# Double-buffering the per-step fold and count results across two PSUM banks, and reordering the vector engine's step loop

A Trainium2 kernel in raw Bass, reviewed for correctness before it was run.

## The reference

~~~python
import numpy as np
import jax
import jax.numpy as jnp
def _softmax(x, axis=-1):
    return jax.nn.softmax(x, axis=axis)
def _gelu(x):
    return jax.nn.gelu(x, approximate=True)
def _silu(x):
    return jax.nn.silu(x)
def _sigmoid(x):
    return jax.nn.sigmoid(x)
def _layernorm(x, axis=-1, eps=1e-05):
    m = jnp.mean(x, axis=axis, keepdims=True)
    v = jnp.var(x, axis=axis, keepdims=True)
    return (x - m) / jnp.sqrt(v + eps)
def _scatter_add(tgt, idx, src, axis=0):
    return tgt.at[idx].add(src)
def _segment_sum(src, seg, n):
    return jax.ops.segment_sum(src, seg, n)
kernel_name = 'mk_gnn_resnorm_d1_gnn_r8_91923a'
def setup_inputs(seed: int=0):
    np.random.seed(seed)
    _w = jnp.asarray
    def _rec_inputs():
        import jax
        import jax.numpy as jnp
        _gk = jax.random.key(seed)
        x = -0.000202 + 1 * jax.random.normal(jax.random.fold_in(_gk, 1), (12500, 64), jnp.float32)
        _s = jax.random.randint(jax.random.fold_in(_gk, 2), (100000,), 0, 12500, jnp.int32)
        _d = jax.random.randint(jax.random.fold_in(_gk, 3), (100000,), 0, 12500, jnp.int32)
        _loop = jnp.arange(12500, dtype=jnp.int32)
        src = jnp.concatenate([_s, _d, _loop])
        dst = jnp.concatenate([_d, _s, _loop])
        _o = jnp.argsort(dst, stable=True)
        src = src[_o]
        dst = dst[_o]
        edge_attr_16 = 0.000283511 + 1.00007 * jax.random.normal(jax.random.fold_in(_gk, 11), (212500, 16), jnp.float32)
        return (x, src, dst, edge_attr_16)
    x, src, dst, edge_attr_16 = _rec_inputs()
    def _L0_gnn_setup():
        import jax, jax.numpy as jnp
        import numpy as np
        N_NODES = 12500
        N_EDGES = 150000
        HID = 64
        EDGE_DIM = 16
        N_LAYERS = 3
        def _gru_cell(x, h, Wih, Whh, bih, bhh):
            gi = x @ Wih + bih
            gh = h @ Whh + bhh
            gi_r, gi_z, gi_n = jnp.split(gi, 3, axis=-1)
            gh_r, gh_z, gh_n = jnp.split(gh, 3, axis=-1)
            r = jax.nn.sigmoid(gi_r + gh_r)
            z = jax.nn.sigmoid(gi_z + gh_z)
            n = jnp.tanh(gi_n + r * gh_n)
            return (1.0 - z) * n + z * h
        key = jax.random.key(seed)
        ks = jax.random.split(key, 16)
        s = 0.1
        return {'node_features': jax.random.normal(ks[0], (N_NODES, HID), jnp.float32), 'edge_index': jax.random.randint(ks[1], (2, N_EDGES), 0, N_NODES, jnp.int32), 'edge_features': jax.random.normal(ks[2], (N_EDGES, EDGE_DIM), jnp.float32), 'enc_W': jax.random.normal(ks[3], (HID, HID), jnp.float32) * s, 'enc_b': jnp.zeros((HID,), jnp.float32), 'msg_W1': jax.random.normal(ks[4], (N_LAYERS, 2 * HID + EDGE_DIM, HID), jnp.float32) * s, 'msg_b1': jnp.zeros((N_LAYERS, HID), jnp.float32), 'msg_W2': jax.random.normal(ks[5], (N_LAYERS, HID, HID), jnp.float32) * s, 'msg_b2': jnp.zeros((N_LAYERS, HID), jnp.float32), 'gru_Wih': jax.random.normal(ks[6], (N_LAYERS, HID, 3 * HID), jnp.float32) * s, 'gru_Whh': jax.random.normal(ks[7], (N_LAYERS, HID, 3 * HID), jnp.float32) * s, 'gru_bih': jnp.zeros((N_LAYERS, 3 * HID), jnp.float32), 'gru_bhh': jnp.zeros((N_LAYERS, 3 * HID), jnp.float32), 'ro_W1': jax.random.normal(ks[8], (HID, HID), jnp.float32) * s, 'ro_b1': jnp.zeros((HID,), jnp.float32), 'ro_W2': jax.random.normal(ks[9], (HID, HID), jnp.float32) * s, 'ro_b2': jnp.zeros((HID,), jnp.float32)}
    _L0_gnn_all = _L0_gnn_setup()
    _L0_gnn_in = {k: v for k, v in _L0_gnn_all.items() if k in ('enc_W', 'enc_b', 'msg_W1', 'msg_b1', 'msg_W2', 'msg_b2', 'gru_Wih', 'gru_Whh', 'gru_bih', 'gru_bhh', 'ro_W1', 'ro_b1', 'ro_W2', 'ro_b2')}
    del _L0_gnn_all
    return {'x': x, 'src': src, 'dst': dst, 'edge_attr_16': edge_attr_16, 'L0_gnn_enc_W': _L0_gnn_in['enc_W'], 'L0_gnn_enc_b': _L0_gnn_in['enc_b'], 'L0_gnn_msg_W1': _L0_gnn_in['msg_W1'], 'L0_gnn_msg_b1': _L0_gnn_in['msg_b1'], 'L0_gnn_msg_W2': _L0_gnn_in['msg_W2'], 'L0_gnn_msg_b2': _L0_gnn_in['msg_b2'], 'L0_gnn_gru_Wih': _L0_gnn_in['gru_Wih'], 'L0_gnn_gru_Whh': _L0_gnn_in['gru_Whh'], 'L0_gnn_gru_bih': _L0_gnn_in['gru_bih'], 'L0_gnn_gru_bhh': _L0_gnn_in['gru_bhh'], 'L0_gnn_ro_W1': _L0_gnn_in['ro_W1'], 'L0_gnn_ro_b1': _L0_gnn_in['ro_b1'], 'L0_gnn_ro_W2': _L0_gnn_in['ro_W2'], 'L0_gnn_ro_b2': _L0_gnn_in['ro_b2']}
def reference(x, src, dst, edge_attr_16, L0_gnn_enc_W, L0_gnn_enc_b, L0_gnn_msg_W1, L0_gnn_msg_b1, L0_gnn_msg_W2, L0_gnn_msg_b2, L0_gnn_gru_Wih, L0_gnn_gru_Whh, L0_gnn_gru_bih, L0_gnn_gru_bhh, L0_gnn_ro_W1, L0_gnn_ro_b1, L0_gnn_ro_W2, L0_gnn_ro_b2):
    import jax
    import jax.numpy as jnp
    def _L0_gnn_ref(node_features, edge_index, edge_features, enc_W, enc_b, msg_W1, msg_b1, msg_W2, msg_b2, gru_Wih, gru_Whh, gru_bih, gru_bhh, ro_W1, ro_b1, ro_W2, ro_b2):
        import jax, jax.numpy as jnp
        import numpy as np
        N_NODES = 12500
        N_EDGES = 150000
        HID = 64
        EDGE_DIM = 16
        N_LAYERS = 3
        def _gru_cell(x, h, Wih, Whh, bih, bhh):
            gi = x @ Wih + bih
            gh = h @ Whh + bhh
            gi_r, gi_z, gi_n = jnp.split(gi, 3, axis=-1)
            gh_r, gh_z, gh_n = jnp.split(gh, 3, axis=-1)
            r = jax.nn.sigmoid(gi_r + gh_r)
            z = jax.nn.sigmoid(gi_z + gh_z)
            n = jnp.tanh(gi_n + r * gh_n)
            return (1.0 - z) * n + z * h
        src, dst = (edge_index[0], edge_index[1])
        n_nodes = node_features.shape[0]
        h = node_features @ enc_W + enc_b
        for l in range(N_LAYERS):
            cat = jnp.concatenate([h[src], h[dst], edge_features], axis=-1)
            m = jax.nn.relu(cat @ msg_W1[l] + msg_b1[l]) @ msg_W2[l] + msg_b2[l]
            agg = jax.ops.segment_sum(m, dst, num_segments=n_nodes)
            h = _gru_cell(agg, h, gru_Wih[l], gru_Whh[l], gru_bih[l], gru_bhh[l])
        return jax.nn.relu(h @ ro_W1 + ro_b1) @ ro_W2 + ro_b2
    edge_index = jnp.stack([src, dst])
    x = _layernorm(x + _L0_gnn_ref(x, edge_index, edge_attr_16, L0_gnn_enc_W, L0_gnn_enc_b, L0_gnn_msg_W1, L0_gnn_msg_b1, L0_gnn_msg_W2, L0_gnn_msg_b2, L0_gnn_gru_Wih, L0_gnn_gru_Whh, L0_gnn_gru_bih, L0_gnn_gru_bhh, L0_gnn_ro_W1, L0_gnn_ro_b1, L0_gnn_ro_W2, L0_gnn_ro_b2), axis=-1)
    return x
_drawn_inputs = setup_inputs
def setup_inputs(seed=0):
    import zlib
    import numpy as np
    out = dict(_drawn_inputs(seed))
    spreads = {'L0_gnn_enc_b': (0.0, 0.1),
     'L0_gnn_msg_b1': (0.0, 0.1),
     'L0_gnn_msg_b2': (0.0, 0.1),
     'L0_gnn_gru_bih': (0.0, 0.298),
     'L0_gnn_gru_bhh': (0.0, 0.375),
     'L0_gnn_ro_b1': (0.0, 0.1),
     'L0_gnn_ro_b2': (0.0, 0.1)}
    factors = {}
    for name, (base, spread) in spreads.items():
        noise = np.random.default_rng([zlib.crc32(name.encode()), seed]).standard_normal(out[name].shape)
        drawn = base * np.exp(spread * noise) if base else spread * noise
        out[name] = jnp.asarray(drawn.astype(out[name].dtype))
    for name, factor in factors.items():
        out[name] = (out[name] * factor).astype(out[name].dtype)
    return out
~~~

## The kernel before

This version passed the check below.

Parts that the change does not touch are left out, as marked.

~~~python
import concourse.bass as bass
from concourse import mybir
from contextlib import ExitStack
F32 = mybir.dt.float32
BF16 = mybir.dt.bfloat16
I32 = mybir.dt.int32
U32 = mybir.dt.uint32
ALU = mybir.AluOpType
ACT = mybir.ActivationFunctionType
AX = mybir.AxisListType
LAYERS = 3
HID = 64
EDGE_DIM = 16
NODES = 12500
EDGES = 212500
EDGE_TILES = 8
STEP = EDGE_TILES * 128
STEPS = -(-EDGES // STEP)
WINDOW = 96
KEDGE = WINDOW + 1 + EDGE_DIM
GROUP = 4
GROUPS = STEPS // GROUP
BLOCKS = 2
RUN = EDGE_TILES // BLOCKS
PAIR = 2 * HID
HOT = WINDOW + 2
LOADS = 16 * (1 + GROUP)
REACH = 48
AHEAD = 22
ROWS = BLOCKS * REACH
LOOP_STEPS = 8
LOOPS = STEPS // LOOP_STEPS
CHUNK = 468
CPART = CHUNK // 4
CHUNKS = -(-NODES // CHUNK)
LOOPED = CHUNKS - 1
HALF = LOOP_STEPS // 2
NPAD = CHUNKS * CHUNK
NWIN = NPAD + WINDOW
MAX_PASSES = NODES // WINDOW + 1
LAST_NODES = NODES - (CHUNKS - 1) * CHUNK
LAST_PARTS = -(-LAST_NODES // 8) * 2
NLAST = (CHUNKS - 1) * CHUNK + LAST_PARTS * 4
GATHER_SLOTS = LOOP_STEPS
LAST_EDGES = EDGES - (STEPS - 1) * STEP
LAST_TILES = -(-LAST_EDGES // 128)
LAST_ROWS = LAST_EDGES - (LAST_TILES - 1) * 128
assert STEPS == GROUP * GROUPS and LAST_TILES == RUN + 1
SHORT = 16 * (EDGE_TILES - LAST_TILES)
CREDIT = GATHER_SLOTS
ROW_SLOTS = 4
PAIRS = CHUNKS // 2
X_PIECES = [(0, 1), (1, 4), (4, 9), (9, 14)]
ENC_PAIRS = PAIRS + 1
RANGES_AFTER = 10
WEIGHTS = 16
ONES = 6
assert CHUNKS == 2 * PAIRS + 1 and LOOPED == LOOPS
GRU_OPS = 6
NORM_OPS = 9
EPS = 1e-5
def build(nc, io):
    with ExitStack() as ctx:
        def sb(name, shape, dt=F32):
            return ctx.enter_context(nc.sbuf_tensor(name, shape, dt))
        def sem(name):
            return ctx.enter_context(nc.semaphore(name))
        p_tab = [nc.dram_tensor(f"p_tab{l}", [NPAD, HID], F32).ap() for l in range(LAYERS)]
        q_tab = [nc.dram_tensor(f"q_tab{l}", [NWIN, HID], F32).ap() for l in range(LAYERS)]
        rel_tab = nc.dram_tensor("rel_tab", [BLOCKS, STEPS * 128], F32).ap()
# ... lines 71 to 107 left out
        rel = sb("rel", [128, STEPS, EDGE_TILES])
        masks = rel[:].rearrange("p s t -> p (s t)").bitcast(BF16).rearrange("p (b j g) -> p b j g", j=2, g=RUN)
        rel_first = sb("rel_first", [128, STEPS, BLOCKS])
        base_f = base_all[0:1, :]
# ... lines 112 to 123 left out
        apart = sb("apart", [128, 1])
        state = sb("state", [128, NWIN])
        sums = sb("sums", [128, NWIN + 4])
        x_halves = sums[:, 0:ENC_PAIRS * CHUNK]
        idx_all = sb("idx_all", [128, STEPS, EDGE_TILES], U32)
        idx = [sb(f"idx{h}", [128, HALF, EDGE_TILES], U32) for h in range(2)]
        p_src_all = sb("p_src", [128, GATHER_SLOTS, EDGE_TILES, HID])
        p_src = [p_src_all[:, s] for s in range(GATHER_SLOTS)]
        dst_steps = p_src_all[0:STEPS // 2, 0:4].rearrange("p s g f -> p (s g f)").bitcast(I32).rearrange("p (j e) -> p j e", j=2)
        hot_all = [sb(f"hot{s}", [128, GROUP * BLOCKS, HOT]) for s in range(2)]
        hot = [hot_all[s][:].rearrange("p b n -> p (b n)")[:, 0:EDGE_TILES * WINDOW].rearrange("p (g n) -> p g n", n=WINDOW) for s in range(2)]
        hot_ones = [hot_all[s][:].rearrange("p b n -> p (b n)").bitcast(BF16).rearrange("p (b n h) -> p b n h", n=HOT, h=2)[:, :, :, 1] for s in range(2)]
        pick = [sb(f"pick{s}", [128, STEP]) for s in range(2)]
        hot_rows = [pick[s][:, 0:GROUP * 128] for s in range(2)]
        windows_sb = sb("windows_sb", [128, GROUP, BLOCKS * PAIR])
        spare = [pick[s][:, GROUP * 128:STEP] for s in range(2)]
        windows_of = [windows_sb[:, s, :] for s in range(GROUP)] + [
            spare[s // 2][:, s % 2 * BLOCKS * PAIR:(s % 2 + 1) * BLOCKS * PAIR] for s in range(GROUP)]
        hot_t_all = windows_sb[:].rearrange("p s f -> p (s f)").bitcast(BF16)
        hot_t = [hot_t_all[:, s * EDGE_TILES * WINDOW:(s + 1) * EDGE_TILES * WINDOW].rearrange("p (g n) -> p g n", n=WINDOW) for s in range(2)]
        source = sb("source", [128, LAYERS, 2, HID])
        pre_all = sb("pre", [128, 2, EDGE_TILES, HID])
        pre = [pre_all[:, s] for s in range(2)]
        both = pre_all[:].rearrange("p s g f -> p (s g f)")
        first_i = both[0:STEPS // 2, 0:2 * BLOCKS * 128].bitcast(I32)
        first_rel = both[0:STEPS // 2, 2 * BLOCKS * 128:4 * BLOCKS * 128]
        msg = [sb(f"msg{s}", [128, EDGE_TILES, HID + 1]) for s in range(2)]
        attrs = [msg[s][:].rearrange("p g f -> p (g f)")[:, 0:GROUP * 128].rearrange("p (s e) -> p s e", e=128) for s in range(2)]
        run_counts = sb("run_counts", [128, GROUP * BLOCKS * 2])
        folds = sb("folds", [128, BLOCKS, PAIR])
        counts_all = sb("counts", [128, 2 * CHUNK], BF16)
        counts = [counts_all[:, s * GROUP * BLOCKS * 34:(s + 1) * GROUP * BLOCKS * 34].rearrange("p (b c) -> p b c", c=34) for s in range(2)]
        chunk = counts_all[:].bitcast(F32)[:, 0:CHUNK]
        chunk_sum = sb("chunk_sum", [128, CHUNK])
        zr = sb("zr", [128, CHUNK])
        n_hi = sb("n_hi", [128, CHUNK])
        zdiff = sb("zdiff", [128, CHUNK])
        h_next = sb("h_next", [128, CHUNK])
        spots = zdiff[0:STEPS // 2, 0:2 * STEPS].rearrange("p (k s) -> p k s", k=2)
        units = h_next[:, 0:128]
        rn, npre, diff = n_hi[0:HID, :], zdiff[0:HID, :], h_next[0:HID, :]
        stage = sb("stage", [CPART, 2, 4, HID])
        enc_stage = [p_src_all[0:CPART, 4 + 2 * s:6 + 2 * s].rearrange("p a g f -> p (a g f)").rearrange(
            "p (h t j f) -> p h t j f", h=2, t=2, j=4) for s in range(2)]
        hid = sb("hid", [HID + 1, CHUNK])
        x_rows = sb("x_rows", [CPART, 4, HID])
        y = sb("y", [CPART, 4, HID])
        yc = sb("yc", [CPART, 4, HID])
        ysq = sb("ysq", [CPART, 4, HID])
        ysum = sb("ysum", [CPART, 4])
        ymean = sb("ymean", [CPART, 4])
        vsum = sb("vsum", [CPART, 4])
        veps = sb("veps", [CPART, 4])
        sd = sb("sd", [CPART, 4])
        rstd = sb("rstd", [CPART, 4])
        y_out = sb("y_out", [CPART, 4, HID])
        bank = [ctx.enter_context(nc.psum_tensor(f"bank{i}", [128, 512], F32)) for i in range(5)]
        iota_ps = bank[0][:, 0:WINDOW]
        sum_ps = bank[1]
        zr_ps, n_ps, pq_ps = bank[2], bank[3], bank[4]
        work_ps = ctx.enter_context(nc.psum_tensor("work_ps", [128, 3 * EDGE_TILES * HID], F32))
        hott_ps = work_ps[:, EDGE_TILES * HID:2 * EDGE_TILES * HID].bitcast(BF16)
        edge_ps = [work_ps[:, 2 * s * EDGE_TILES * HID:(2 * s + 1) * EDGE_TILES * HID] for s in range(2)]
        pre_ps = [edge_ps[s].rearrange("p (g f) -> p g f", f=HID) for s in range(2)]
        both_ps = [work_ps[:, s * EDGE_TILES * HID:(s + 2) * EDGE_TILES * HID] for s in range(2)]
        low_ps, high_ps = (edge_ps[s][:, 0:STEPS] for s in range(2))
        apart_ps = hott_ps[:].bitcast(F32)[:, 0:1]
        node_ps = [bank[0][:, 0:BLOCKS * PAIR], bank[4][:, 0:BLOCKS * PAIR]]
        fold_ps = sum_ps[:, 0:WINDOW]
        spots_ps = sum_ps[:, 256:256 + HOT]
        row_ps = sum_ps[:, 256 + HOT:257 + HOT]
        count_ps = sum_ps[0:34, 128:128 + WINDOW]
        consts = sem("consts")
        dst_in = sem("dst_in")
        steps_in = sem("steps_in")
        weights_in = sem("weights_in")
        extremes = sem("extremes")
        reduced = sem("reduced")
        ranges_ps = sem("ranges_ps")
        setup = sem("setup")
        vw_ps = sem("vw_ps")
        vw_sb = sem("vw_sb")
        zero_rows = sem("zero_rows")
        zeroed = sem("zeroed")
        cleared = sem("cleared")
        sums_clear = sem("sums_clear")
        state_in = sem("state_in")
        nodes_in = [sem(f"nodes_in{s}") for s in range(2)]
        bias_ready = sem("bias_ready")
        enc_bias_ps = sem("enc_bias_ps")
        enc_bias = sem("enc_bias")
        idx_all_in = sem("idx_all_in")
        first_in = sem("first_in")
# ... lines 217 to 227 left out
        hot_t_made = sem("hot_t_made")
        mixed = sem("mixed")
        with_edge = sem("with_edge")
        joined = sem("joined")
        masked = sem("masked")
        folded = sem("folded")
        spread_out = sem("spread_out")
        kept = sem("kept")
        counted = sem("counted")
        in_psum = sem("in_psum")
# ... lines 238 to 367 left out
        def _(sp):
# ... lines 369 to 426 left out
            def group_inputs(n, g):
                if n >= 2:
                    sp.wait_ge(mixed, GROUP * (n - 1))
                sp.dma_start(attrs[n % 2], io["edge_k"][g].rearrange("q (s p) -> q s p", p=128)).then_inc(edges_in[n % 2], 16)
                wide = GROUP * 128
# ... lines 432 to 434 left out
            def group_windows(l, n, g):
                bases = group_bases(sp, mybir.EngineType.SP, g)
                for j in range(GROUP):
                    here = q_tab[l][bass.ds(bases[j], REACH), :]
                    pairs = bass.AP(here.tensor, here.offset, [[HID, REACH], [1, PAIR]])
                    sp.dma_start(windows_of[GROUP * (n % 2) + j][0:REACH, 0:PAIR], pairs).then_inc(edges_in[n % 2], 16)
            def shift_counts(c):
                sp.wait_ge(kept, last_of(0, c) + 1)
                first = max(c * CHUNK, 1)
                end = c * CHUNK + 4 * parts(c)
                sp.dma_start(state[34:35, first:end], state[33:34, first - 1:end - 1]).then_inc(shifted, 16)
            def chunk_nodes(c):
                if c >= 2:
                    sp.wait_ge(enc_h, c - 1)
                here = slice(c * CHUNK, c * CHUNK + 4 * parts(c))
                sp.dma_start(state[HID:128, here], io["x_t"][:, here]).then_inc(nodes_in[c % 2], 16)
            def fast_rows(c):
                if c:
# ... lines 453 to 483 left out
        def _(pool):
# ... lines 485 to 514 left out
            for n, rows in enumerate(ones):
                if n:
                    pool.wait_ge(cleared, n)
                nc.gpsimd.memset(rows, 1.0).then_inc(cleared, 1)
            nc.gpsimd.memset(state[0:HID, :], 0.0).then_inc(cleared, 1)
            passes, slow = load_flags(pool)
            def lead(l, m, k, g, s):
# ... lines 522 to 556 left out
        def _(pe):
            pe.wait_ge(enc_in, 32)
            nc.tensor.matmul(pq_ps[:, 0:2 * HID], enc_wt[HID:128].rearrange("d h k -> d (h k)"), w1_nodes[HID:128, 0, :],
                             start=True, stop=True).then_inc(w1_ps, 1)
            pe.wait_ge(w1_sb, 1)
            for i in range(ENC_PAIRS):
# ... lines 563 to 565 left out
                if i == RANGES_AFTER:
                    pe.wait_ge(reduced, 1)
                    for k, ps in enumerate((low_ps, high_ps)):
                        nc.tensor.matmul(ps, units[0:STEPS // 2, :], spots[:, k, :], start=True, stop=True)
                    pe.wait_ge(apart_done, 1)
                    nc.tensor.matmul(apart_ps, units, apart[:], start=True, stop=True).then_inc(ranges_ps, 1)
                if i >= 2:
                    pe.wait_ge(enc_staged, i - 1)
                xv = x_halves[:, cols(i)].rearrange("q (p j) -> q j p", j=4)
                for j in range(4):
                    at = j % 2 * 4 * HID
                    last = nc.tensor.matmul(enc_ps_of[i % 2][j // 2][0:CPART, at:at + 4 * HID], xv[:, j, :],
                                            enc_w1[:].rearrange("q h n -> q (h n)"), start=True, stop=True)
                last.then_inc(enc_projected, 1)
            pe.wait_ge(enc_staged, ENC_PAIRS)
            pe.wait_ge(weights_in, 16 * WEIGHTS)
            for l in range(LAYERS):
                if l:
                    pe.wait_ge(vw_sb, l)
                nc.tensor.matmul(zr_ps[:, 0:3 * HID], w2t_b2[:, l, 0:2 * HID], wih[:, l, :], start=True, stop=True)
                nc.tensor.matmul(n_ps[0:HID + 1, 0:3 * HID], w2t_b2[:, l, 2 * HID:], wih[:, l, :], start=True, stop=True).then_inc(vw_ps, 1)
            pe.wait_ge(vw_sb, LAYERS)
            pe.wait_ge(cleared, ONES)
            pe.wait_ge(consts, 2)
            pe.wait_ge(bias_ready, 1)
            for t in range(2):
                last = nc.tensor.matmul(n_ps[0:WINDOW + 1, 0:HID], enc_b_last[HID:128, :], w1_nodes[HID:128, 0, t * HID:(t + 1) * HID],
                                        start=(t == 0), stop=(t == 1))
            last.then_inc(enc_bias_ps, 1)
            pe.wait_ge(enc_bias, 2)
            passes, slow = load_flags(pe)
            def lead(l, m, k, g, s):
# ... lines 598 to 600 left out
                for g in range(EDGE_TILES):
                    last = nc.tensor.transpose(hott_ps[0:WINDOW, g * 128:(g + 1) * 128], hot_t[s][:, g, :], ident[:])
                last.then_inc(flipped, 1)
            def front(l, m, k, g, s):
# ... lines 605 to 608 left out
                for g in range(EDGE_TILES):
                    last = nc.tensor.matmul(pre_ps[s][:, g, :], pick[s][0:KEDGE, g * 128:(g + 1) * 128],
                                            source[0:KEDGE, l, s, :], start=True, stop=True)
                last.then_inc(combined, 1)
            def back(l, m, k, g, s):
# ... lines 614 to 617 left out
                for g in range(EDGE_TILES):
                    last = nc.tensor.matmul(sum_ps[0:HID + 1, 0:WINDOW], msg[s][:, g, :], hot[s][:, g, :],
                                            start=(g == 0), stop=(g == EDGE_TILES - 1))
                last.then_inc(scattered, 1)
            def chunk_begin(l, c):
# ... lines 623 to 626 left out
                if l == 0:
                    settle(pe)
                    nc.tensor.matmul(n_ps[HID:128, 0:w], enc_w[HID:128, :], chunk[HID:128, 0:w],
                                     start=True, stop=True).then_inc(enc_ps, 1)
                    pe.wait_ge(enc_h, c + 1)
                for ps, g in ((zr_ps, 0), (n_ps, 2 * HID)):
                    nc.tensor.matmul(ps[:, 0:w], gate_w[HID:128, l, g:g + 128], chunk[HID:128, 0:w], start=True, stop=False)
            def chunk_stage(l, j, c, last):
                n, w = before(l, c), 4 * parts(c)
                if j == 0:
                    pe.wait_ge(chunk_in, n + 1)
                    for ps, g in ((zr_ps, 0), (n_ps, 2 * HID)):
                        end = nc.tensor.matmul(ps[:, 0:w], sum_w[0:HID + 1, l, g:g + 128], chunk_sum[0:HID + 1, 0:w], start=False, stop=True)
                    end.then_inc(gates_ps, 1)
                if j == 3:
                    pe.wait_ge(gru, GRU_OPS * (n + 1) + 1)
                    if l < LAYERS - 1:
                        pe.wait_ge(staged, n + 1)
                        hn = h_next[:, 0:w].rearrange("q (p j) -> q j p", j=4)
                        for q in range(4):
                            end = nc.tensor.matmul(pq_ps[0:parts(c), q * 128:(q + 1) * 128], hn[HID:128, q, :],
                                                   w1_nodes[HID:128, l + 1, :], start=True, stop=True)
                        end.then_inc(projected, 1)
                    else:
                        settle(pe)
                        nc.tensor.matmul(zr_ps[0:HID, 0:w], ro_w1[HID:128, :], h_next[HID:128, 0:w],
                                         start=True, stop=True).then_inc(hid_ps, 1)
                if j == 4 and l == LAYERS - 1:
                    pe.wait_ge(hid_ready, c + 2)
                    pe.wait_ge(norm, c * NORM_OPS + 1)
                    hv = hid[:, 0:w].rearrange("q (p j) -> q j p", j=4)
                    for q in range(4):
                        end = nc.tensor.matmul(pq_ps[0:parts(c), q * HID:(q + 1) * HID], hv[:, q, :], ro_w2b[:],
                                               start=True, stop=True)
                    end.then_inc(y_ps, 1)
            def mix(k):
                l, m, n, s = k // STEPS, k % STEPS, k // GROUP, k % GROUP
                if s == 0:
                    pe.wait_ge(edges_in[n % 2], LOADS * (n // 2 + 1))
                    pe.wait_ge(ahead_in[n % 2], 16 * GROUP * (n // 2 + 1))
                    pe.wait_ge(hot_t_made, n + 1)
                if m == 0:
                    pe.wait_ge(bias_rows, 48 * (l + 1))
                nc.tensor.matmul(edge_ps[k % 2], attrs[n % 2][:, s, :], w1_edges[:, l, :], start=True, stop=True)
                nc.tensor.matmul(node_ps[k % 2], hot_rows[n % 2][0:ROWS + 1, s * 128:(s + 1) * 128],
                                 windows_of[k % (2 * GROUP)][0:ROWS + 1, :], start=True, stop=True).then_inc(mixed, 1)
            def spread_step(k):
                l, n, s = k // STEPS, k // GROUP, k % GROUP
                pe.wait_ge(folded, k + 1)
                if l == 0:
                    for b in range(BLOCKS):
                        nc.tensor.matmul(count_ps, counts[n % 2][:, s * BLOCKS + b, :], hot_ones[n % 2][:, s * BLOCKS + b, 1:WINDOW + 1],
                                         start=(b == 0), stop=(b == BLOCKS - 1))
                for b in range(BLOCKS):
                    last = nc.tensor.matmul(fold_ps, folds[:, b, :], hot_all[n % 2][:, s * BLOCKS + b, 1:WINDOW + 1],
                                            start=(b == 0), stop=(b == BLOCKS - 1))
                last.then_inc(spread_out, 1)
            def fast_chunk(l, c, j):
                n, w, here = before(l, c), 4 * parts(c), slice(c * CHUNK, c * CHUNK + 4 * parts(c))
                if j == 0:
                    if n:
                        pe.wait_ge(staged, min(n, (LAYERS - 1) * CHUNKS))
                    if l == LAYERS - 1 and c:
                        pe.wait_ge(norm, (c - 1) * NORM_OPS + 4)
                    if l == 0:
                        pe.wait_ge(nodes_in[c % 2], 16 * (c // 2 + 1))
                        nc.tensor.matmul(n_ps[HID:128, 0:w], enc_w[HID:128, :], state[HID:128, here], start=True, stop=True).then_inc(enc_ps, 1)
                        pe.wait_ge(enc_h, c + 1)
                    if l == 0:
                        pe.wait_ge(shifted, 16 * (c + 1))
                    pe.wait_ge(chunk_in, n + 1)
                    for ps, g in ((zr_ps, 0), (n_ps, 2 * HID)):
                        nc.tensor.matmul(ps[:, 0:w], gate_w[:, l, g:g + 128], state[:, here], start=True, stop=False)
                        end = nc.tensor.matmul(ps[:, 0:w], sum_w[:, l, g:g + 128], chunk_sum[:, 0:w], start=False, stop=True)
                    end.then_inc(gates_ps, 1)
                if j == 3:
                    pe.wait_ge(gru, GRU_OPS * (n + 1))
                    if l < LAYERS - 1:
                        hn = state[:, here].rearrange("q (p j) -> q j p", j=4)
                        for q in range(4):
                            end = nc.tensor.matmul(zr_ps[0:parts(c), q * PAIR:(q + 1) * PAIR], hn[HID:128, q, :],
                                                   w1_nodes[HID:128, l + 1, :], start=True, stop=True)
                        end.then_inc(projected, 1)
                    else:
                        nc.tensor.matmul(zr_ps[0:HID, 0:w], ro_w1[HID:128, :], state[HID:128, here],
                                         start=True, stop=True).then_inc(hid_ps, 1)
                if j == 4 and l == LAYERS - 1:
                    pe.wait_ge(hid_ready, c + 1)
                    hv = hid[:, 0:w].rearrange("q (p j) -> q j p", j=4)
                    for q in range(4):
                        end = nc.tensor.matmul(n_ps[0:parts(c), q * HID:(q + 1) * HID], hv[:, q, :], ro_w2b[:],
                                               start=True, stop=True)
                    end.then_inc(y_ps, 1)
# ... lines 720 to 745 left out
        def _(act):
# ... lines 747 to 779 left out
            def chunk_begin(l, c):
# ... lines 781 to 784 left out
                settle(act)
                nc.scalar.copy(chunk[HID:128, 0:w], state[HID:128, bass.ds(c * CHUNK, w)]).then_inc(chunk_h_in, 1)
            def chunk_stage(l, j, c, last):
                n, w = before(l, c), 4 * parts(c)
                if j == 0:
                    act.wait_ge(summed, done(last))
                    settle(act)
                    nc.scalar.copy(chunk_sum[0:HID + 1, 0:w], sums[0:HID + 1, bass.ds(c * CHUNK, w)]).then_inc(chunk_in, 1)
                if j == 1:
                    act.wait_ge(gates_ps, n + 1)
# ... lines 795 to 798 left out
                if j == 3 and l < LAYERS - 1:
                    act.wait_ge(gru, GRU_OPS * (n + 1) + 1)
                    settle(act)
                    nc.scalar.copy(state[HID:128, bass.ds(c * CHUNK, w)], h_next[HID:128, 0:w]).then_inc(h_kept, 1)
                if j == 4 and l < LAYERS - 1:
                    act.wait_ge(projected, n + 2)
# ... lines 805 to 825 left out
            def fast_chunk(l, c, j):
                n, w, at = before(l, c), 4 * parts(c), c * CHUNK
                if j == 0:
                    act.wait_ge(kept, last_of(l, c) + 1)
                    nc.scalar.copy(chunk_sum[0:HID, 0:w], sums[0:HID, at + 1:at + 1 + w])
                    nc.scalar.copy(chunk_sum[HID:128, 0:w], sums[HID:128, at:at + w]).then_inc(chunk_in, 1)
                if j == 1:
                    act.wait_ge(gates_ps, n + 1)
# ... lines 834 to 859 left out
            def windows_ahead(l, n, g):
                bases = group_bases(act, mybir.EngineType.Activation, g)
                for j in range(GROUP):
                    here = q_tab[l][bass.ds(bases[j] + AHEAD, REACH), :]
                    pairs = bass.AP(here.tensor, here.offset, [[HID, REACH], [1, PAIR]])
                    act.dma_start(windows_of[GROUP * (n % 2) + j][REACH:ROWS, PAIR:2 * PAIR], pairs).then_inc(ahead_in[n % 2], 16)
            with act.If(slow == 0):
                act.wait_ge(enc_bias, 2)
                for l in range(LAYERS):
                    if l:
                        act.wait_ge(mixed, l * STEPS)
                    else:
                        act.wait_ge(windows_clear, 1)
                    row = source[WINDOW:WINDOW + 1, l].rearrange("o t f -> o (t f)").unsqueeze(1)
                    for at, n in ((windows_sb[:].rearrange("p s f -> p (s f)"), 2 * GROUP), (spare[0], GROUP), (spare[1], GROUP)):
                        act.dma_start(at[ROWS:ROWS + 1, :].rearrange("o (n f) -> o n f", f=PAIR), row.to_broadcast([1, n, PAIR])).then_inc(bias_rows, 16)
                    all_stored(act, l)
                    for g in range(2):
                        windows_ahead(l, GROUPS * l + g, g)
                    for m in range(STEPS):
                        if m % GROUP == 0 and GROUP <= m < STEPS - GROUP:
                            g = m // GROUP + 1
                            act.wait_ge(mixed, GROUP * (GROUPS * l + g - 1))
                            windows_ahead(l, GROUPS * l + g, g)
                        for c, j in chunk_stages(m):
# ... lines 885 to 888 left out
            with act.Else():
# ... lines 890 to 893 left out
                act.sem_inc(out_done, 16)
                act.dma_start(state[HID:128, 0:NPAD], io["x_t"]).then_inc(state_in, 16)
                act.wait_ge(vw_sb, LAYERS)
                nc.scalar.copy(sum_w[HID:HID + 1, :, 0:3 * HID], count_w[HID:HID + 1]).then_inc(vw_sb, 1)
# ... lines 898 to 902 left out
        def _(dve):
# ... lines 904 to 909 left out
            nc.vector.memset(units, 1.0)
            nc.vector.memset(sums[:, ENC_PAIRS * CHUNK:], 0.0).then_inc(sums_clear, 1)
            dve.wait_ge(consts, 2)
            dve.wait_ge(steps_in, 16)
# ... lines 914 to 991 left out
            for i in range(2):
                nc.vector.memset(sums[:, ENC_PAIRS // 2 * CHUNK * i:ENC_PAIRS // 2 * CHUNK * (i + 1)], 0.0).then_inc(sums_clear, 1)
            dve.wait_ge(enc_bias_ps, 1)
            for s in range(2):
# ... lines 996 to 1021 left out
            def trail(l, m, k, g, s):
                base = dve.value_load(base_i[0:1, bass.ds(m, 1)], min_val=0, max_val=NODES)
                dve.wait_ge(scattered, done(k))
                dve.wait_ge(summed, single_free(k))
                here = bass.ds(base, WINDOW)
                nc.vector.tensor_tensor(sums[0:HID + 1, here], sum_ps[0:HID + 1, 0:WINDOW], sums[0:HID + 1, here],
                                        ALU.add).then_inc(summed, 1)
            def end_pass(l, w, k):
# ... lines 1030 to 1049 left out
            def chunk_stage(l, j, c, last):
                n, w = before(l, c), 4 * parts(c)
                g0 = GRU_OPS * n + 1
                if j == 1:
                    dve.wait_ge(chunk_in, n + 1)
                    dve.wait_ge(summed, done(last))
                    nc.vector.tensor_copy(sums[0:HID + 1, bass.ds(c * CHUNK, w)], zeros[0:HID + 1, 0:w]).then_inc(gru, 1)
                    dve.wait_ge(zr_ready, n + 1)
                    nc.vector.scalar_tensor_tensor(rn[:, 0:w], n_ps[HID:128, 0:w], bias_hn[HID:128, l:l + 1], zr[HID:128, 0:w],
# ... lines 1059 to 1097 left out
            def make_hot(n):
                g = n % GROUPS
                first = rel_first[:, GROUP * g:GROUP * (g + 1), :].rearrange("p s b -> p (s b)").unsqueeze(2).to_broadcast([128, GROUP * BLOCKS, HOT])
                nc.vector.tensor_tensor(hot_all[n % 2][:], first, spots_ps.unsqueeze(1).to_broadcast([128, GROUP * BLOCKS, HOT]), ALU.is_equal)
                if n < GROUPS:
                    runs = masks[:, GROUP * BLOCKS * g:GROUP * BLOCKS * (g + 1)].rearrange("p b j g -> p (b j) g")
                    nc.vector.tensor_reduce(run_counts[:], runs, AX.X, ALU.add).then_inc(counted, 1)
                    dve.wait_ge(counted, n + 1)
                    nc.vector.tensor_copy(counts[n % 2][:, :, 32:34], run_counts[:].rearrange("p (b j) -> p b j", j=2))
            def make_hot_t(n):
                rows = hot_rows[n % 2][0:ROWS, :]
# ... lines 1109 to 1114 left out
                return 16 * (EDGE_TILES * full - (EDGE_TILES - LAST_TILES) * short)
            def edge_sums(k):
                m, r = k % STEPS, k % ROW_SLOTS
                rows = p_src[r].rearrange("p t f -> p (t f)")
                dve.wait_ge(gathered[r], landed(k))
                dve.wait_ge(mixed, k + 1)
                nc.vector.tensor_tensor(rows, edge_ps[k % 2], rows, ALU.add).then_inc(with_edge, 1)
                five = [128, BLOCKS, 2, RUN, HID]
                dve.wait_ge(with_edge, k + 1)
                nc.vector.tensor_tensor(
                    both_ps[k % 2].rearrange("p (f b j g) -> p b j g f", b=BLOCKS, j=2, g=RUN),
                    rows.rearrange("p (b g f) -> p b g f", b=BLOCKS, g=RUN).unsqueeze(2).to_broadcast(five),
                    node_ps[k % 2].rearrange("p (b j f) -> p b j f", b=BLOCKS, j=2).unsqueeze(3).to_broadcast(five), ALU.add).then_inc(joined, 1)
            def drop_masked(k):
                m = k % STEPS
                dve.wait_ge(joined, k + 1)
                runs = both_ps[k % 2].rearrange("p (f e) -> p f e", f=HID)
                edge_masks = masks[:, BLOCKS * m:BLOCKS * (m + 1)].rearrange("p b j g -> p (b j g)").unsqueeze(1).to_broadcast([128, HID, 2 * EDGE_TILES])
                nc.vector.scalar_tensor_tensor(runs, runs, 0.0, edge_masks, ALU.max, ALU.mult).then_inc(masked, 1)
            def fold(k):
                dve.wait_ge(masked, k + 1)
                nc.vector.tensor_reduce(folds[:].rearrange("p b (j f) -> p (b j) f", j=2), both_ps[k % 2].rearrange("p (f e g) -> p e f g", g=RUN, f=HID),
                                        AX.X, ALU.add).then_inc(folded, 1)
            def keep(k, base):
                dve.wait_ge(spread_out, k + 1)
                if k < STEPS:
                    here = bass.ds(base, WINDOW)
                    nc.vector.tensor_tensor(state[32:34, here], count_ps[32:34, :], state[32:34, here], ALU.add)
                here = bass.ds(base + 1, WINDOW)
                nc.vector.tensor_tensor(sums[:, here], fold_ps, sums[:, here], ALU.add).then_inc(kept, 1)
            def fast_chunk(l, c, j):
                n, w, here = before(l, c), 4 * parts(c), slice(c * CHUNK, c * CHUNK + 4 * parts(c))
                g0 = GRU_OPS * n
                if j == 0 and l == 0:
                    dve.wait_ge(enc_ps, c + 1)
                    nc.vector.tensor_scalar(state[HID:128, here], n_ps[HID:128, 0:w], enc_b[HID:128, :], None,
                                            ALU.add).then_inc(enc_h, 1)
                if j == 1:
                    dve.wait_ge(chunk_in, n + 1)
                    nc.vector.memset(sums[:, c * CHUNK:c * CHUNK + (w if c < CHUNKS - 1 else w + 4)], 0.0).then_inc(gru, 1)
                    dve.wait_ge(zr_ready, n + 1)
                    nc.vector.scalar_tensor_tensor(rn[:, 0:w], n_ps[HID:128, 0:w], bias_hn[HID:128, l:l + 1], zr[HID:128, 0:w],
                                                   ALU.add, ALU.mult).then_inc(gru, 1)
                    dve.wait_ge(gru, g0 + 2)
                    nc.vector.tensor_tensor(npre[:, 0:w], n_ps[0:HID, 0:w], rn[:, 0:w], ALU.add).then_inc(gru, 1)
                if j == 2:
                    dve.wait_ge(n_ready, n + 1)
                    nc.vector.tensor_tensor(n_ps[0:HID, 0:w], state[HID:128, here], n_ps[HID:128, 0:w], ALU.subtract).then_inc(gru, 1)
                    dve.wait_ge(gru, g0 + 4)
                    nc.vector.tensor_tensor(zdiff[HID:128, 0:w], zr[0:HID, 0:w], n_ps[0:HID, 0:w], ALU.mult).then_inc(gru, 1)
                    dve.wait_ge(gru, g0 + 5)
                    nc.vector.tensor_tensor(state[HID:128, here], n_ps[HID:128, 0:w], zdiff[HID:128, 0:w], ALU.add).then_inc(gru, 1)
                if j == 5 and l == LAYERS - 1:
                    n0, p = c * NORM_OPS, parts(c)
# ... lines 1169 to 1192 left out
            with dve.If(slow == 0):
# ... lines 1194 to 1197 left out
                nc.vector.memset(windows_sb[:], 0.0)
                for s in range(2):
                    last = nc.vector.memset(spare[s], 0.0)
                last.then_inc(windows_clear, 1)
                dve.wait_ge(prepared, 7)
                nc.vector.memset(last_masks[:, 0, 1:], 0.0)
                nc.vector.memset(last_masks[:, 1, :], 0.0)
                nc.vector.memset(counts_all[:], 0.0)
                nc.vector.tensor_tensor(rel_first[:], dst_i[:].rearrange("p s (b g) -> p s b g", g=RUN)[:, :, :, 0],
                                        base_all[:].unsqueeze(2).to_broadcast([128, STEPS, BLOCKS]), ALU.subtract).then_inc(prepared, 1)
                dve.wait_ge(prepared, 8)
                nc.vector.tensor_copy(row_ps, row_f[:]).then_inc(in_psum, 1)
                dve.wait_ge(in_psum, 2)
                make_hot(0)
                make_hot_t(0)
                for l in range(LAYERS):
                    bases = None
                    for m in range(STEPS):
                        k = l * STEPS + m
                        edge_sums(k)
                        drop_masked(k)
                        if m:
                            keep(k - 1, bases[(m - 1) % GROUP])
                        if m % GROUP == 1 and k // GROUP + 1 < LAYERS * GROUPS:
                            make_hot(k // GROUP + 1)
                        if m % GROUP == 2 and k // GROUP + 1 < LAYERS * GROUPS:
                            make_hot_t(k // GROUP + 1)
                        fold(k)
                        if m % GROUP == 0:
                            bases = group_bases(dve, mybir.EngineType.DVE, m // GROUP)
                        for c, j in chunk_stages(m):
                            fast_chunk(l, c, j)
                    keep(l * STEPS + STEPS - 1, bases[GROUP - 1])
                    for j in range(LOOP_STEPS):
                        fast_chunk(l, LOOPED, j)
            with dve.Else():
                for credit in (hot_t_ready, hot_ready, added, summed):
                    dve.sem_inc(credit, CREDIT)
                dve.sem_inc(gru, 1)
                dve.sem_inc(norm, 1)
                dve.wait_ge(prepared, 7)
                nc.vector.tensor_tensor(rel[:], dst_i[:], base_all[:].unsqueeze(2).to_broadcast([128, STEPS, EDGE_TILES]), ALU.subtract).then_inc(prepared, 1)
                dve.wait_ge(prepared, 8)
                for l in range(LAYERS):
                    if l:
                        dve.wait_ge(gru, GRU_OPS * CHUNKS * l + 1)
                    run_slow(dve, l, passes, lead, front, back, trail, chunk_begin, chunk_stage, end_pass, end_passes)
def kernel(**inputs):
    import numpy as np
    import concourse.bacc as bacc
# ... lines 1248 to 1250 left out
    def pad(v, n, fill=0):
        out = np.full((n,) + v.shape[1:], fill, v.dtype)
        out[:len(v)] = v
        return out
    place = np.arange(padded).reshape(STEPS, BLOCKS, 128, RUN)
    place[-1, -1] = place[-1, -1].reshape(RUN, 128).T
    src = pad(a["src"], padded)[place]
    dst = pad(a["dst"], padded, NODES)
# ... lines 1259 to 1298 left out
    for name, v in arrays.items():
# ... lines 1300 to 1303 left out
        io[name] = nc.dram_tensor(f"in_{name}", v.shape, dt, kind="ExternalInput").ap()
    io["out"] = nc.dram_tensor("out", (NODES, HID), F32, kind="ExternalOutput").ap()
# ... lines 1306 to 1309 left out
~~~

## The change

The change lets the vector engine reduce step k before it collects the scattered sums of step k-1, so TensorE's spread of one step overlaps more vector work. To allow this, `folds`, `fold_ps` and `count_ps` each get two copies chosen by `k % 2`. The PSUM copies go into the unused columns of banks 0 and 4, beside `node_ps`. An extra wait on `mixed` in `keep` keeps VectorE's reads of those banks apart from the next node matmul.

~~~diff
--- before.py
+++ after.py
@@ -149,9 +149,9 @@
         first_rel = both[0:STEPS // 2, 2 * BLOCKS * 128:4 * BLOCKS * 128]
         msg = [sb(f"msg{s}", [128, EDGE_TILES, HID + 1]) for s in range(2)]
         attrs = [msg[s][:].rearrange("p g f -> p (g f)")[:, 0:GROUP * 128].rearrange("p (s e) -> p s e", e=128) for s in range(2)]
         run_counts = sb("run_counts", [128, GROUP * BLOCKS * 2])
-        folds = sb("folds", [128, BLOCKS, PAIR])
+        folds = [sb("folds", [128, BLOCKS, PAIR])[:], both[:, 0:BLOCKS * PAIR].rearrange("p (b f) -> p b f", b=BLOCKS)]
         counts_all = sb("counts", [128, 2 * CHUNK], BF16)
         counts = [counts_all[:, s * GROUP * BLOCKS * 34:(s + 1) * GROUP * BLOCKS * 34].rearrange("p (b c) -> p b c", c=34) for s in range(2)]
         chunk = counts_all[:].bitcast(F32)[:, 0:CHUNK]
         chunk_sum = sb("chunk_sum", [128, CHUNK])
@@ -188,12 +188,12 @@
         both_ps = [work_ps[:, s * EDGE_TILES * HID:(s + 2) * EDGE_TILES * HID] for s in range(2)]
         low_ps, high_ps = (edge_ps[s][:, 0:STEPS] for s in range(2))
         apart_ps = hott_ps[:].bitcast(F32)[:, 0:1]
         node_ps = [bank[0][:, 0:BLOCKS * PAIR], bank[4][:, 0:BLOCKS * PAIR]]
-        fold_ps = sum_ps[:, 0:WINDOW]
+        fold_ps = [bank[b][:, 256:256 + WINDOW] for b in (0, 4)]
         spots_ps = sum_ps[:, 256:256 + HOT]
         row_ps = sum_ps[:, 256 + HOT:257 + HOT]
-        count_ps = sum_ps[0:34, 128:128 + WINDOW]
+        count_ps = [bank[b][0:34, 384:384 + WINDOW] for b in (0, 4)]
         consts = sem("consts")
         dst_in = sem("dst_in")
         steps_in = sem("steps_in")
         weights_in = sem("weights_in")
@@ -674,12 +674,12 @@
                 l, n, s = k // STEPS, k // GROUP, k % GROUP
                 pe.wait_ge(folded, k + 1)
                 if l == 0:
                     for b in range(BLOCKS):
-                        nc.tensor.matmul(count_ps, counts[n % 2][:, s * BLOCKS + b, :], hot_ones[n % 2][:, s * BLOCKS + b, 1:WINDOW + 1],
+                        nc.tensor.matmul(count_ps[k % 2], counts[n % 2][:, s * BLOCKS + b, :], hot_ones[n % 2][:, s * BLOCKS + b, 1:WINDOW + 1],
                                          start=(b == 0), stop=(b == BLOCKS - 1))
                 for b in range(BLOCKS):
-                    last = nc.tensor.matmul(fold_ps, folds[:, b, :], hot_all[n % 2][:, s * BLOCKS + b, 1:WINDOW + 1],
+                    last = nc.tensor.matmul(fold_ps[k % 2], folds[k % 2][:, b, :], hot_all[n % 2][:, s * BLOCKS + b, 1:WINDOW + 1],
                                             start=(b == 0), stop=(b == BLOCKS - 1))
                 last.then_inc(spread_out, 1)
             def fast_chunk(l, c, j):
                 n, w, here = before(l, c), 4 * parts(c), slice(c * CHUNK, c * CHUNK + 4 * parts(c))
@@ -1132,17 +1132,19 @@
                 edge_masks = masks[:, BLOCKS * m:BLOCKS * (m + 1)].rearrange("p b j g -> p (b j g)").unsqueeze(1).to_broadcast([128, HID, 2 * EDGE_TILES])
                 nc.vector.scalar_tensor_tensor(runs, runs, 0.0, edge_masks, ALU.max, ALU.mult).then_inc(masked, 1)
             def fold(k):
                 dve.wait_ge(masked, k + 1)
-                nc.vector.tensor_reduce(folds[:].rearrange("p b (j f) -> p (b j) f", j=2), both_ps[k % 2].rearrange("p (f e g) -> p e f g", g=RUN, f=HID),
+                nc.vector.tensor_reduce(folds[k % 2].rearrange("p b (j f) -> p (b j) f", j=2), both_ps[k % 2].rearrange("p (f e g) -> p e f g", g=RUN, f=HID),
                                         AX.X, ALU.add).then_inc(folded, 1)
             def keep(k, base):
                 dve.wait_ge(spread_out, k + 1)
+                if k % STEPS < STEPS - 2:
+                    dve.wait_ge(mixed, k + 3)
                 if k < STEPS:
                     here = bass.ds(base, WINDOW)
-                    nc.vector.tensor_tensor(state[32:34, here], count_ps[32:34, :], state[32:34, here], ALU.add)
+                    nc.vector.tensor_tensor(state[32:34, here], count_ps[k % 2][32:34, :], state[32:34, here], ALU.add)
                 here = bass.ds(base + 1, WINDOW)
-                nc.vector.tensor_tensor(sums[:, here], fold_ps, sums[:, here], ALU.add).then_inc(kept, 1)
+                nc.vector.tensor_tensor(sums[:, here], fold_ps[k % 2], sums[:, here], ALU.add).then_inc(kept, 1)
             def fast_chunk(l, c, j):
                 n, w, here = before(l, c), 4 * parts(c), slice(c * CHUNK, c * CHUNK + 4 * parts(c))
                 g0 = GRU_OPS * n
                 if j == 0 and l == 0:
@@ -1215,15 +1217,15 @@
                     for m in range(STEPS):
                         k = l * STEPS + m
                         edge_sums(k)
                         drop_masked(k)
-                        if m:
-                            keep(k - 1, bases[(m - 1) % GROUP])
                         if m % GROUP == 1 and k // GROUP + 1 < LAYERS * GROUPS:
                             make_hot(k // GROUP + 1)
                         if m % GROUP == 2 and k // GROUP + 1 < LAYERS * GROUPS:
                             make_hot_t(k // GROUP + 1)
                         fold(k)
+                        if m:
+                            keep(k - 1, bases[(m - 1) % GROUP])
                         if m % GROUP == 0:
                             bases = group_bases(dve, mybir.EngineType.DVE, m // GROUP)
                         for c, j in chunk_stages(m):
                             fast_chunk(l, c, j)
~~~

## The check

The check is the build for the chip, then a run in the instruction-level simulator with its race detector on. The run must end, and the outputs must be finite and agree with the reference within bounds. The ways it can end:

A. it passes
B. a data race: two accesses to the same memory (SBUF, PSUM or DRAM) that nothing orders, a PSUM bank conflict among them
C. a semaphore race: a wait that different increments can meet, or an increment or clear that is not ordered with a wait and can change what the wait sees
D. deadlock or hang: instructions wait on each other for ever, whether the build finds the cycle, the simulator stops, or the run times out
E. NaN or inf turns up in an output or on the way
F. wrong values: finite, but they differ from the reference by more than the check allows
G. a read of memory that was never written or still holds another tile's data, or an access out of bounds
H. the build refuses the kernel: no space, an operand or instruction that the hardware rules do not allow, or a check of the builder such as low-precision accumulation
I. the chip stops the program with an error

## The review, before the run

The omitted parts include PE's fast loop, `chunk_stages` and `last_of`. `mix` has no `folded` wait of its own, yet `edge_ps[k % 2]` is reused two steps later. The passing version therefore needs `mix(k+2)` after `spread_step(k)` in PE order.

**Banks 0 and 4.** Node results use columns 0:256, fold 256:352 and count 384:480, so nothing overlaps within 512 columns. For one parity:
- `mix(k)` comes before the node read through `mixed, k + 1`.
- The node read comes before `spread_step(k)` through `folded, k + 1`.
- `spread_step(k)` and `mix(k+2)` come before `keep(k)` through `spread_out, k + 1` and `mixed, k + 3`.
- `keep(k)` comes before `spread_step(k+2)`, which waits for a fold issued later on DVE.

For the last two steps of a layer the `mixed` wait is skipped. The next PE write to those banks is the next layer's `mix`. It needs windows loaded from tables that depend on the final `kept`. Safe.

**Written bits.** Count, fold and node groups each open and close in sequence on PE. A later `start=True` clears bits, not data. Safe.

**`folds`.** `fold(k+2)` overwrites the copy read by `spread_step(k)`, and `keep(k)` waited for that spread one trip earlier. The second copy overlays `first_i`, whose use feeds `rel_tab` and so precedes the first mix. `first_rel` starts at column 512. Each fold writes all 256 columns.

**`make_hot` before `keep`.** At k=4q+1 it overwrites `hot_all[(q+1) % 2]` and `counts`, last read by `spread_step(4q-1)`. `keep(4q-1)` on the previous trip already waited for `spread_out` 4q. `spots_ps` and `row_ps` stay in bank 1, which the fast path's PE no longer writes. Safe.

**Deadlock.** `keep(k-1)` on trip k needs `mix(k+1)`, which needs `folded` k, met on the previous trip. `make_hot_t` for a group runs one trip before that group's first mix. ACT issues `windows_ahead` four steps ahead. A cycle would need PE to place a chunk stage before `mix(k+2)` with `last_of` equal to that same step, which is unlikely.

**Successive `keep`s on `sums`: the place of least trust.** `keep` reads, adds to and writes `sums[:, here]`. Bases move about 60 nodes per step and the window is 96, so consecutive windows overlap. DVE program order alone does not make a same-engine read-after-write safe; the Trainium skill's "VectorE: DVE Perf Modes" page says so. The code agrees: the slow path guards its own accumulation with `dve.wait_ge(summed, single_free(k))`, and `with_edge`, `joined`, `masked` and `counted` are all self-waits.

Before the change, `keep(k-1)` preceded `fold(k)`. The chain `folded` → spread → `spread_out` therefore ordered every `keep` after the one before it. Now `fold(k)` precedes `keep(k-1)`, and that chain no longer covers it.

Inside the loop, `edge_sums(k+1)` still orders the pair: it waits on `with_edge`, incremented by a DVE instruction issued after `keep(k-1)`.

At the layer's end no `edge_sums` intervenes. With STEPS=208, DVE runs `fold(207)`, `keep(206)`, `chunk_stages(207)`, `keep(207)`. The last waits only for `spread_out` 208, which descends from `fold(207)`, issued before `keep(206)`. Neither `keep` takes the `mixed` wait, and nothing waits on `kept` here. In layer 0 `state[32:34, here]` has the same exposure.

A DVE self-wait inside `chunk_stages(207)` could close this. Stages 1 and 2 contain one (`gru`), and stage 5 of the last layer probably does. Stages 3, 4 and 7 show no DVE work. All 26 full chunks must finish inside the loop. Chunk 25 is complete near step 202, so its late stages plausibly fall on step 207. If all its stages were flushed there, the pair would be ordered.

**Shapes, dtypes and numerics.** The rearranges are contiguous, each add has one PSUM operand, partition starts are 0 and 32, and the arithmetic order is unchanged.

Chances: A 0.40, B 0.47, C 0.01, D 0.05, E 0.01, F 0.02, G 0.01, H 0.02, I 0.01.

Forecast: B

## The result

The version failed with a data race.

~~~text
RaceCondition: Single-core race (core 0)
READ(state) without proper synchronization with prior op WRITE(state) which is DVE instruction #1704, but this READ is only synchronized with DVE instructions through #1703.
Prior Instruction I-48315 : DVE TensorTensor out=[dt.float32@state_set:R[DVE_tmp_48320][[12732, 2], [1, 96]]] in=[dt.float32@bank0_set+16768:[[512, 2], [1, 96]], dt.float32@state_set:R[DVE_tmp_48320][[12732, 2], [1, 96]]] op=AluOpType.add 
Current Instruction I-48330 : DVE TensorTensor out=[dt.float32@state_set:R[DVE_tmp_48335][[12732, 2], [1, 96]]] in=[dt.float32@bank4_set+16768:[[512, 2], [1, 96]], dt.float32@state_set:R[DVE_tmp_48335][[12732, 2], [1, 96]]] op=AluOpType.add 
~~~

## The repair

A later version passed the same check. Against the failing version:

~~~diff
--- before.py
+++ after.py
@@ -1133,18 +1133,20 @@
                 nc.vector.scalar_tensor_tensor(runs, runs, 0.0, edge_masks, ALU.max, ALU.mult).then_inc(masked, 1)
             def fold(k):
                 dve.wait_ge(masked, k + 1)
                 nc.vector.tensor_reduce(folds[k % 2].rearrange("p b (j f) -> p (b j) f", j=2), both_ps[k % 2].rearrange("p (f e g) -> p e f g", g=RUN, f=HID),
                                         AX.X, ALU.add).then_inc(folded, 1)
             def keep(k, base):
                 dve.wait_ge(spread_out, k + 1)
                 if k % STEPS < STEPS - 2:
                     dve.wait_ge(mixed, k + 3)
+                if k % STEPS == STEPS - 1:
+                    dve.wait_ge(kept, k)
                 if k < STEPS:
                     here = bass.ds(base, WINDOW)
                     nc.vector.tensor_tensor(state[32:34, here], count_ps[k % 2][32:34, :], state[32:34, here], ALU.add)
                 here = bass.ds(base + 1, WINDOW)
                 nc.vector.tensor_tensor(sums[:, here], fold_ps[k % 2], sums[:, here], ALU.add).then_inc(kept, 1)
             def fast_chunk(l, c, j):
                 n, w, here = before(l, c), 4 * parts(c), slice(c * CHUNK, c * CHUNK + 4 * parts(c))
                 g0 = GRU_OPS * n
                 if j == 0 and l == 0:
~~~

## Why

The fault lies in the new position of `keep` together with the layer's closing call. `keep(k - 1, ...)` now comes after `fold(k)`, and the last `keep(l * STEPS + STEPS - 1, bases[GROUP - 1])` follows the loop with no `edge_sums` between it and the `keep` before it.

`keep` is a read-modify-write: it reads and rewrites `state[32:34, here]` in layer 0, then `sums[:, here]`. With 212500 edges over 12500 nodes, a node has 17 edges on average. A step of 1024 edges therefore spans about 60 nodes, while the window is 96 wide, so neighbouring windows overlap by roughly 36 columns on average. The second add has to see the first one's result.

Before the change, at the end of a layer DVE issued `keep(206)`, then `fold(207)`, then `keep(207)`. The last one waits for `spread_out` 208. `spread_step(207)` raises it after waiting for `folded` 208, and `fold(207)` raises that. Since `fold(207)` came after `keep(206)`, the wait covered `keep(206)` too.

After the change the order is `fold(207)`, `keep(206)`, the chunk stages of step 207, `keep(207)`. The wait on `spread_out` 208 still descends from `fold(207)`, but that now precedes `keep(206)`. The `mixed` wait is skipped for both calls, because 206 and 207 are not below `STEPS - 2` = 206.

The message fits:
- Offset 16768 is 32 × 512 + 384, which is `count_ps[...][32:34, :]`.
- The prior add reads bank 0, so its k is even. The current add reads bank 4, so its k is odd.
- Both update `state`, so k is below 208.
- The writer is #1704 and synchronisation reaches only #1703. In code order the DVE instruction just before the `state` add of `keep(206)` is the `tensor_reduce` of `fold(207)`, since `keep(k - 1, ...)` directly follows `fold(k)` in the loop. That is exactly where the chain from `spread_out` ends.

The message does not name the trip. The repair does: it adds a wait only where `k % STEPS == STEPS - 1`, and the `state` add runs only for `k < STEPS`, so the only `state` pair it alters is 206 and 207. The message also shows that whatever `chunk_stages(207)` emitted in layer 0 did not order the pair.

The repair is `if k % STEPS == STEPS - 1: dve.wait_ge(kept, k)`. `kept` rises once per `keep`. At k = 207 the wait asks for 207, which the 207 calls `keep(0)` to `keep(206)` supply. At 415 and 623 the count works the same way. The increment sits on the `sums` add, the last instruction of `keep`, behind the `state` add in the same in-order queue, so the wait covers both tensors. It is a completion wait on the earlier `keep`, and with it the version passes.

Inside the loop no such wait is needed. `edge_sums(k+1)` waits for `with_edge` from an instruction issued after `keep(k-1)`, which orders it before `keep(k)`. The repaired version leaves those trips alone and passes.

The bank move, the second `folds` copy, the `k % 2` indexing, the earlier `make_hot` and the wait for `mixed, k + 3` play no part; the repair leaves all of them in place.

Not settled: whether the `sums` adds of the same pair, or the ends of layers 1 and 2, would also have been reported. The run stopped at the first report. By the code the `sums` pair in layer 0 has the same gap; not run separately.

## On a chip

Harm is possible but not shown. The Trainium skill's "VectorE: DVE Perf Modes" page reports that a Vector op reading the tail of what the op just before it wrote can get stale columns without a semaphore, which here would lose additions in the overlapping nodes. It also reports that one intervening Vector op removed the effect: the `state` pair has at least the `sums` add of `keep(206)` between, while the `sums` pair in layers 1 and 2 may have none, depending on chunk stages that are not shown.

## The review in hindsight

The review forecast B and named the pair. The deciding step was to follow what the wait in `keep` descends from: "Now `fold(k)` precedes `keep(k-1)`, and that chain no longer covers it." It then looked for another ordering edge on each trip. It found `edge_sums(k+1)` inside the loop and none at the layer's end, where "The last waits only for `spread_out` 208, which descends from `fold(207)`, issued before `keep(206)`."

Both halves are borne out. The checker's limit of #1703 against a writer at #1704 matches a chain that ends at `fold(207)`. The repaired version adds a wait only at the last step of a layer and passes.

It put `sums` first and `state` as having "the same exposure". The report came on `state`, because that add stands first in `keep` and the check reached layer 0 first. The open question for this pair was a self-wait inside `chunk_stages(207)`, which lay in left-out lines. The review said so and gave A a chance of 0.40. The report contradicts no step of the argument.

## What to carry to other kernels

When two instructions of one engine are swapped, ask which waits used to order a third instruction through a round trip by another engine. A wait proves only what was issued up to the instruction its chain starts from, so moving a writer behind that start takes it out of that wait's cover. Check the last trip of a loop and the code after it separately, since an edge supplied by the next trip's first instruction is missing there. On the Vector engine, program order alone does not make a read-modify-write of overlapping windows safe; check that each one waits, directly or through a chain, for the one before it to complete.
